# A change to a kernel

A Trainium2 kernel in raw Bass. Each change is traced through the code before it is run; then its result is given, and at the end why.

## The inputs

From the reference program:

~~~python
kernel_name = 'mk_flamingo_gated_d4_seqx_r8_39d388'
~~~

The reference program's inputs, by name, type and shape:

~~~text
x: float32 [32, 64, 128]
ctx_768: float32 [32, 64, 96]
g_xattn: float32 [4]
g_ffn: float32 [4]
L0_xattn_Wq: float32 [128, 128]
L0_xattn_bq: float32 [128]
L0_xattn_Wk: float32 [96, 128]
L0_xattn_bk: float32 [128]
L0_xattn_Wv: float32 [96, 128]
L0_xattn_bv: float32 [128]
L0_ffn_w_gate: float32 [512, 128]
L0_ffn_w_up: float32 [512, 128]
L0_ffn_w_down: float32 [128, 512]
L1_xattn_ln1_g: float32 [128]
L1_xattn_ln1_b: float32 [128]
L1_xattn_ln2_g: float32 [96]
L1_xattn_ln2_b: float32 [96]
L1_xattn_Wq: float32 [128, 128]
L1_xattn_bq: float32 [128]
L1_xattn_Wk: float32 [96, 128]
L1_xattn_bk: float32 [128]
L1_xattn_Wv: float32 [96, 128]
L1_xattn_bv: float32 [128]
L1_xattn_Wo: float32 [128, 128]
L1_xattn_bo: float32 [128]
L1_ffn_gate_w: float32 [16, 128]
L1_ffn_w1: float32 [16, 128, 128]
L1_ffn_w2: float32 [16, 128, 128]
L1_ffn_shared_gu: float32 [256, 128]
L1_ffn_shared_down: float32 [128, 128]
L2_xattn_Wq: float32 [128, 128]
L2_xattn_Wk: float32 [96, 128]
L2_xattn_Wv: float32 [96, 128]
L2_xattn_Wo: float32 [128, 128]
L2_xattn_bo: float32 [128]
L2_ffn_w_gate: float32 [128, 8]
L2_ffn_w1: float32 [8, 128, 256]
L2_ffn_w3: float32 [8, 128, 256]
L2_ffn_w2: float32 [8, 256, 128]
L3_xattn_w_q: float32 [128, 128]
L3_xattn_b_q: float32 [128]
L3_xattn_w_k: float32 [96, 128]
L3_xattn_b_k: float32 [128]
L3_xattn_w_v: float32 [96, 128]
L3_xattn_b_v: float32 [128]
L3_xattn_w_o: float32 [128, 128]
L3_xattn_b_o: float32 [128]
L3_ffn_Wg: float32 [8, 128]
L3_ffn_W1: float32 [8, 352, 128]
L3_ffn_W2: float32 [8, 352, 128]
L3_ffn_W3: float32 [8, 128, 352]
~~~

## The kernel

This version passes the check below. Parts that the changes do not touch are left out, as marked.

~~~python
from contextlib import ExitStack
import numpy as np
import concourse.bass as bass
from concourse import mybir
F32 = mybir.dt.float32
BF16 = mybir.dt.bfloat16
F32R = mybir.dt.float32r
U32 = mybir.dt.uint32
I32 = mybir.dt.int32
ALU = mybir.AluOpType
ACT = mybir.ActivationFunctionType
AX = mybir.AxisListType
P = 128
SEQS, LEN, DIM = 32, 64, 128
CTX = 96
TILES = SEQS * LEN // P
EPS = 1e-5
HEADS, HEAD = 16, 8
# ... lines 19 to 22 left out
ATT_DEPTH = 8
QFF_DEPTH = 6
C_IDENT, C_HEAD, C_VALUE, C_SEQ, C_IOTA, C_ABOVE, C_ROW, C_SPILL, C_END = 0, 128, 132, 260, 388, 428, 556, 572, 611
EXPERTS, BLOCKS = 8, 39
# ... lines 27 to 44 left out
        self.par = r % 2
        self.half = pair + r // 2
        self.least = least_pair * 2 + r
def tile_steps(eng, body, depth):
    def steps(pair, least, ends):
        for r in range(2):
            def at(d, r=r):
                tile = Tile(pair, r - d, least)
                if ends and not 0 <= tile.t < TILES:
                    return None
                return tile
            body(at)
    for pair in range((TILES + depth + 1) // 2):
        steps(pair, pair, True)
def build(nc, a, out):
    with ExitStack() as ctx:
        def sb(name, shape, dt=F32):
            return ctx.enter_context(nc.sbuf_tensor(name, shape, dt))
        def sem(name):
            return ctx.enter_context(nc.semaphore(name))
        x = sb("x", [P, TILES, DIM])
        const = sb("const", [P, C_END])
# ... lines 67 to 73 stand in the diff
        row_number = const[:, C_ROW:C_SPILL]
        spill_row = const[:, C_SPILL:C_END]
        ident16 = sb("ident16", [P, P], BF16)
        ones = sb("ones", [P, P])
        gates = sb("gates", [P, 8])
        att_w = sb("att_w", [P, 4, 4, P])
        att_col = sb("att_col", [P, 4, 2])
        att_row = sb("att_row", [1, 4, 2, P])
        ln_col = sb("ln_col", [P, 4])
        ctx_nat = sb("ctx_nat", [P, 2, P])
        ctx_norm = sb("ctx_norm", [P, 2, P])
# ... lines 85 to 93 left out
        nr_t = sb("nr_t", [P, 3, TILES])
        xn = sb("xn", [P, 2, P])
# ... lines 96 to 101 stand in the diff
        vz = sb("vz", [P, 4, 8, 2, 32])
        rinvT = sb("rinvT", [P, P])
# ... lines 104 to 111 stand in the diff
        bias_row = sb("bias_row", [P, P])
        value_col = sb("value_col", [P, 4])
# ... lines 114 to 133 left out
        v1 = xT
# ... lines 135 to 156 left out
        sg = sb("sg", [P, 2, 512])
# ... lines 158 to 161 left out
        w_up = w_block[:, 0:EXPERTS * 704].rearrange("p (e n) -> p e n", e=EXPERTS)
        w_down = w_block[:, EXPERTS * 704:].rearrange("p (e c n) -> p e c n", e=EXPERTS, c=3)
# ... lines 164 to 173 left out
        hits = sb("hits", [P, 2, TILES, EXPERTS])
        hit_pos = sb("hit_pos", [P, 2, TILES, EXPERTS])
# ... lines 176 to 182 stand in the diff
        slot = sb("slot", [P, 2, TILES], U32)
        ps = ctx.enter_context(nc.psum_tensor("ps", [P, 8, 512], F32))
        p_score = ps[:, 0:4, 0:256]
        p_o, p_sum = ps[:, 5, 0:P], ps[:, 5, P:2 * P]
        p_in = ps[:, 6, 0:256]
        p_v = ps[:, 7, 0:256]
# ... lines 189 to 194 left out
        ctx_loaded = [sem("ctx_loaded0"), sem("ctx_loaded1")]
        ln_link = sem("ln_link")
        xn_ready = sem("xn_ready")
        xnn_ready = sem("xnn_ready")
        row_done, row_copied, x_biased = sem("row_done"), sem("row_copied"), sem("x_biased")
        x_stats, ctx_stats, moe_stats = sem("x_stats"), sem("ctx_stats"), sem("moe_stats")
        in_turned, in_copied = sem("in_turned"), sem("in_copied")
        qk_projected, v_projected = sem("qk_projected"), sem("v_projected")
# ... lines 203 to 208 stand in the diff
        x_done = sem("x_done")
        qw_step, qw_rounded, qw_turned, qw_copied = sem("qw_step"), sem("qw_rounded"), sem("qw_turned"), sem("qw_copied")
# ... lines 211 to 261 left out
        for L, m in MOES.items():
# ... lines 263 to 269 left out
        for par in range(2):
# ... lines 271 to 277 left out
        def x_ready(eng, sub, tile=None):
# ... lines 279 to 285 left out
            else:
                base = {1: 0, 2: 16, 3: 32, 5: 48, 7: 64}[sub]
                eng.wait_ge(x_done, base + (TILES if tile is None else tile.t + 1))
        xn_base = {0: 0, 4: 16, 6: 32}
        x_done_base = {0: 0, 1: 16, 2: 32, 4: 48, 6: 64}
# ... lines 291 to 301 left out
        ATT = [Att(L) for L in range(4)]
        def free_again(eng, s, base, tile, lag, per=1):
            if base + per * (tile.least - lag + 1) > 0:
                eng.wait_ge(s, base + per * (tile.t - lag + 1))
        def att_sync(sp, A):
            def body(at):
                if (i := at(0)) is not None:
                    free_again(sp, in_turned, A.base, i, 2)
                    sp.dma_start(ctx_nat[:, i.par, 0:CTX], ctx_d[i.t]).then_inc(ctx_loaded[i.par], 16)
            tile_steps(sp, body, 0)
        def att_pool(pool, A):
            def body(at):
                if (i := at(0)) is not None:
                    pool.wait_ge(roots_ready, A.L - 1)
                    free_again(pool, in_turned, A.base, i, 2)
                    norm_tile(pool, A.sub, i)
                if (i := at(2)) is not None:
                    r = i.par
                    pool.wait_ge(in_turned, A.base + i.t + 1)
                    pool.wait_ge(row_copied, A.L + 1)
                    pool.tensor_tensor(x[:, i.t, :], x[:, i.t, :], bias_row[:, :], ALU.add).then_inc(x_biased, 1)
                    pool.wait_ge(qk_copied, A.base + i.t + 1)
                    free_again(pool, scored, A.base, i, 2)
                    pool.tensor_tensor(kx[:, r, :, :, :],
# ... lines 326 to 331 stand in the diff
                qff_scales(dve)
                dve.wait_ge(ctx_all_loaded, 16)
            else:
# ... lines 335 to 337 left out
                elif A.L == 2:
# ... lines 339 to 341 left out
                    combine(dve, BLOCK[2])
                    norm_roots(dve, 0, done=(roots_ready, 2))
# ... lines 344 to 349 stand in the diff
                linked_ln(dve, dve.tensor_tensor(second, second, rstd[:, 0, :], ALU.mult))
# ... lines 351 to 364 stand in the diff
                    else:
                        r = i.par
                        dve.tensor_scalar(xnn[:, r, :], x[:, i.t, :], moments[:, 0, i.t, 0:1], rstd[:, 2, bass.ds(i.t, 1)],
                                          ALU.subtract, ALU.mult)
# ... lines 369 to 438 stand in the diff
        ln_links = [0]
        def linked_ln(dve, ins):
# ... lines 441 to 443 left out
        def tile_stats(dve, i, base):
            dve.bn_stats(stats[:, 0, i.t, :], x[:, i.t, :]).then_inc(x_stats, 1)
# ... lines 446 to 449 left out
        def norm_roots(dve, first, last=None, done=None):
# ... lines 451 to 458 left out
            some = slice(first, last + 1)
            root, var, half, guess = rstd[:, some, :], nr_a[:, some, :], nr_t[:, some, :], nr_i[:, some, :]
            linked(dve.tensor_scalar(var, moments[:, some, :, 1], EPS, None, ALU.add))
            linked(dve.tensor_scalar(guess, var.bitcast(I32), 1, None, ALU.arith_shift_right))
            linked(dve.tensor_scalar(root.bitcast(I32), guess, -1.0, float(0x5F3759DF), ALU.mult, ALU.add))
            for n in range(3):
                linked(dve.tensor_tensor(half, var, root, ALU.mult))
                linked(dve.scalar_tensor_tensor(half, half, -0.5, root, ALU.mult, ALU.mult))
                ins = dve.scalar_tensor_tensor(root, half, 1.5, root, ALU.add, ALU.mult)
# ... lines 468 to 472 left out
        def norm_tile(eng, sub, i):
            eng.tensor_scalar(xn[:, i.par, :], x[:, i.t, :], moments[:, 0, i.t, 0:1], rstd[:, 0, bass.ds(i.t, 1)],
# ... lines 475 to 491 stand in the diff
                    free_again(act, v_projected, A.base, i, 2)
                    if A.L == 1:
# ... lines 494 to 506 stand in the diff
                    act.copy(oT[:, i.par, :], A.p_oT).then_inc(o_copied, 1)
# ... lines 508 to 637 stand in the diff
                qff_sum_tensor(pe)
            else:
                if A.L != 2:
# ... lines 641 to 647 stand in the diff
        p_hq = p16[:, 1024:1024 + 512]
        def qff_scales(dve):
# ... lines 650 to 655 left out
            linked(dve.tensor_reduce(q_sum[:, 0:3], q_nat[:, :, :], AX.X, ALU.add, apply_absolute_value=True))
            dve.wait_ge(qw_turned, 1)
            linked(dve.tensor_scalar(q_mean[:, 0:3], ps[:, 3, 0:3], 1.0 / (INNER * DIM), EPS, ALU.mult, ALU.max))
            linked(dve.reciprocal(q_scale[:, 0:3], q_mean[:, 0:3]))
            linked(dve.tensor_scalar(q_mean[:, 6:7], q_mean[:, 2:3], gates[:, 4:5], None, ALU.mult))
# ... lines 661 to 671 left out
        def qff_vector(dve):
# ... lines 673 to 675 left out
            def normalise(g):
                some = slice(4 * g, 4 * g + 4)
# ... lines 678 to 683 left out
                dve.reciprocal(q_top[:, 2, some], q_top[:, 1, some]).then_inc(xq_asked, 1)
            def quantise(g):
                dve.wait_ge(xq_scaled, g + 1)
                dve.tensor_scalar(xq[:, 4 * g:4 * g + 4, :], xn_all[:, 4 * g:4 * g + 4, :], -ROUND, None, ALU.add).then_inc(xq_ready, 1)
# ... lines 688 to 697 left out
            def body(at):
                if (i := at(5)) is not None:
                    dve.wait_ge(q_down, i.t + 1)
                    dve.wait_ge(hs_ready, 2 * i.t + 2)
                    dve.scalar_tensor_tensor(x[:, i.t, :], ps[:, Q_Y + i.par, 0:P], hs_down[:, bass.ds(i.t, 1)], x[:, i.t, :],
                                             ALU.mult, ALU.add).then_inc(x_done, 1)
# ... lines 704 to 709 left out
                if (i := at(1)) is not None:
                    r = i.par
                    dve.wait_ge(hid_ready, i.t + 1)
                    dve.tensor_reduce(hs_col[:, r, 0:1], hid[:, r, :], AX.X, ALU.max, apply_absolute_value=True).then_inc(hs_top, 1)
                if (i := at(6)) is not None:
                    dve.wait_ge(x_done, 16 + i.t + 1)
# ... lines 716 to 720 left out
                if (i := at(1)) is not None:
                    r = i.par
                    dve.wait_ge(hs_floor, i.t + 1)
                    dve.reciprocal(hs_inv[:, r:r + 1], hs_col[:, r, 1:2]).then_inc(hs_ready, 1)
                    dve.tensor_scalar(hs_down[:, bass.ds(i.t, 1)], hs_col[:, r, 1:2], q_mean[:, 6:7], None, ALU.mult).then_inc(hs_ready, 1)
            tile_steps(dve, body, QFF_DEPTH)
        def qff_pool(pool):
            def body(at):
                if (i := at(3)) is not None:
                    r = i.par
                    pool.wait_ge(hq_scaled, i.t + 1)
                    free_again(pool, hq_turned, 0, i, 2)
                    pool.tensor_scalar(hq[:, r, :], hq_t[:, r, :], -ROUND, None, ALU.add).then_inc(hq_ready, 1)
            tile_steps(pool, body, QFF_DEPTH)
        def qff_turn_weights(act):
            for n in range(3):
                act.wait_ge(qw_turned, n + 2)
                act.copy(qw[:, n, :], p16[:, 1024 * (n % 2):1024 * (n % 2) + 512]).then_inc(qw_copied, 1)
        def qff_scalar(act):
            def scale(g):
# ... lines 741 to 745 left out
            for g in range(4):
# ... lines 747 to 749 left out
                act.copy(xqT[:, 4 * g:4 * g + 4, :], p16[:, 1024 * (g % 2):1024 * (g % 2) + 512].rearrange("p (t q) -> p t q", q=P)).then_inc(xq_copied, 1)
            act.wait_ge(q_gu_ready, 1)
            def body(at):
                if (i := at(2)) is not None:
                    r = i.par
                    act.wait_ge(hs_ready, 2 * i.t + 2)
                    free_again(act, hq_ready, 0, i, 2)
                    act.activation(hq_t[:, r, :], hid[:, r, :], ACT.Identity, bias=round_col[:, 0:1], scale=hs_inv[:, r:r + 1]).then_inc(hq_scaled, 1)
                if (i := at(0)) is not None:
                    r = i.par
                    act.wait_ge(gu_ready, i.t + 1)
                    free_again(act, hid_ready, 0, i, 2)
                    act.activation(sil[:, r, :], ps[:, Q_G[r], :], ACT.Silu, scale=q_gu[:, i.t, 0:1]).then_inc(silu_done, 1)
                if (i := at(3)) is not None:
                    act.wait_ge(hq_turned, i.t + 1)
                    free_again(act, q_down, 0, i, 2)
                    act.copy(hqT[:, i.par, :, :], p_hq.rearrange("p (c q) -> p c q", q=P)).then_inc(hq_copied, 1)
# ... lines 767 to 780 left out
        def qff_tensor(pe):
# ... lines 782 to 791 left out
            def body(at):
                if (i := at(0)) is not None:
                    r = i.par
                    free_again(pe, hid_ready, 0, i, 2)
                    pe.matmul(ps[:, Q_G[r], :], xqT[:, i.t, :], qw[:, 0, :], start=True, stop=True)
                    pe.matmul(ps[:, Q_U[r], :], xqT[:, i.t, :], qw[:, 1, :], start=True, stop=True).then_inc(gu_ready, 1)
                if (i := at(4)) is not None:
                    r = i.par
                    pe.wait_ge(hq_copied, i.t + 1)
                    free_again(pe, x_done, 16, i, 2)
                    for c in range(4):
                        last = pe.matmul(ps[:, Q_Y + r, 0:P], hqT[:, r, c, :], qw[:, 2, P * c:P * c + P], start=(c == 0), stop=(c == 3))
                    last.then_inc(q_down, 1)
                if (i := at(3)) is not None:
                    pe.wait_ge(hq_ready, i.t + 1)
                    free_again(pe, hq_copied, 0, i, 1)
                    for c in range(4):
                        last = pe.transpose(p_hq[:, P * c:P * c + P], hq[:, i.par, P * c:P * c + P], ident16[:, :])
                    last.then_inc(hq_turned, 1)
# ... lines 811 to 839 left out
        def wait_free(eng, s, base, per, n, lag=2):
            if base + per * (n.least - lag + 1) > 0:
                eng.wait_ge(s, base + per * (n.n - lag + 1))
        def moe_sync(sp, M):
            sp.wait_ge(x_done, 32)
# ... lines 845 to 895 left out
        def moe_tensor(pe, M):
            L, nc_ = M.layer, len(M.pieces)
            ub, yb, sub = base_units[L], 4 * base_passes[L], 2 * L + 1
# ... lines 899 to 902 left out
            def body(n, more):
# ... lines 904 to 941 left out
        def moe_scalar(act, M):
# ... lines 943 to 945 left out
            def body(n, more):
                r = n.par
                up = L != 1 or (isinstance(n.n, int) and n.n == 0)
                for g in range(4):
                    for c, (off, size) in enumerate(M.pieces):
                        k = g * nc_ + c
                        act.wait_ge(units_up, ub + M.units * n.n + k + 1)
                        if up:
                            if ub + M.units * n.least + k - 1 > 0:
                                act.wait_ge(units_h, ub + M.units * n.n + k - 1)
                            act.activation(sg[0:size, k % 2, :], ps[0:size, BANK_G[k % 2], :], ACT.Silu).then_inc(units_silu, 1)
                        else:
                            wait_free_group(act, moe_y, yb, n, g, 2)
                            act.activation(h[0:size, g % 2, c, :], ps[0:size, BANK_G[k % 2], :], ACT.Silu).then_inc(units_h, 1)
                    if more and g == 1:
                        copy_weights(act, M, n.next())
                if more:
                    split_scalar(act, M, n.next())
# ... lines 964 to 993 left out
        def moe_vector(dve, M):
            L, nc_ = M.layer, len(M.pieces)
            ub, yb, sub = base_units[L], 4 * base_passes[L], 2 * L + 1
# ... lines 997 to 1000 left out
            for g in range(4):
                some = slice(4 * g, 4 * g + 4)
# ... lines 1003 to 1039 left out
            def body(n, more):
                up = L != 1 or (isinstance(n.n, int) and n.n == 0)
                def add(g):
# ... lines 1043 to 1045 left out
                    for j in range(4):
                        t = 4 * g + j
                        last = dve.scalar_tensor_tensor(x[:, t, :], ps[:, BANK_Y[g % 2], P * j:P * j + P], ew[:, t, bass.ds(n.n, 1)],
# ... lines 1049 to 1241 left out
        def blocks_tensor(pe, B):
# ... lines 1243 to 1263 left out
            if L == 3:
                for e in range(2, EXPERTS):
                    turn_expert(e)
                pe.wait_ge(w3_copied, EXPERTS)
# ... lines 1268 to 1271 left out
            def turn_rows(b):
# ... lines 1273 to 1275 left out
                pe.transpose(ps[:, BANK_X, 0:P], b_x[:, b % 6, NOTE:ROW], ident).then_inc(b_turned, 1)
# ... lines 1277 to 1327 left out
        def blocks_sync(sp, B):
# ... lines 1329 to 1331 left out
            def load_rows(b):
                sp.dma_start(b_x[:, b % 6, :], B.rows[P * b:P * b + P, :]).then_inc(b_loaded[b % 6], 16)
# ... lines 1334 to 1346 left out
        def blocks_pool(pool, B):
# ... lines 1348 to 1350 left out
            for t in range(TILES):
                for k in range(2):
                    to = bass.IndirectOffsetOnAxis(ap=slot[:, k, t:t + 1], axis=0)
                    pool.indirect_dma_start(B.rows, to, sent[:, t, :], None).then_inc(rows_placed, 16)
# ... lines 1355 to 1374 left out
        def setup_sync(sp):
# ... lines 1376 to 1380 left out
            def weights(L):
                for k, name in enumerate(NAMES[L]):
                    if name:
                        rows = P if k in (0, 3) else CTX
# ... lines 1385 to 1417 left out
        def setup_pool(pool):
# ... lines 1419 to 1427 left out
            pool.memset(ctx_norm[:, :, :], 0.0).then_inc(setup_pad, 1)
# ... lines 1429 to 1436 left out
        def setup_vector(dve):
            dve.wait_ge(const_loaded, 16)
            dve.wait_ge(setup_loaded, SETUP)
            dve.wait_ge(setup_pad, 1)
            dve.tensor_copy(ident16[:, :], ident).then_inc(setup_done, 1)
# ... lines 1442 to 1447 stand in the diff
            for L in (1, 3):
                ins = pool.tensor_scalar(value_bias[:, L, :], ones[:, :], value_col[:, L:L + 1], None, ALU.mult)
# ... lines 1450 to 1452 left out
        def _(sp):
            later = setup_sync(sp)
            sp.wait_ge(setup_pad, 1)
            att_sync(sp, ATT[0])
            later()
            sp.wait_ge(zero_ready, 2)
            for rows in (rows2, rows3):
                sp.dma_start(rows.rearrange("(p a) d -> p a d", p=P), empty[:, :, :]).then_inc(rows_zeroed, 16)
            sp.wait_ge(rows_zeroed, 32)
            sp.wait_ge(x_done, 32)
# ... lines 1463 to 1476 left out
        def _(pool):
# ... lines 1478 to 1481 left out
            for L in (2, 3):
                att_pool(pool, ATT[L])
                blocks_pool(pool, BLOCK[L])
        @block.scalar
        def _(act):
            act.wait_ge(setup_loaded, SETUP)
            act.activation(gates[:, :], gates[:, :], ACT.Tanh).then_inc(gates_done, 1)
            for L in range(4):
# ... lines 1490 to 1496 stand in the diff
                    qff_scalar(act)
                elif L == 1:
# ... lines 1499 to 1502 left out
        def _(pe):
# ... lines 1504 to 1506 left out
            for L in range(4):
# ... lines 1508 to 1514 stand in the diff
                    qff_prepare_tensor(pe)
                if L == 0:
                    qff_tensor(pe)
                elif L == 1:
# ... lines 1519 to 1562 left out
~~~

## The check

Each version is built for the chip and then run in the instruction-level simulator with its race detector on. The run must end, and the outputs must be finite and agree with the reference within bounds. A version can fail by a data race, a semaphore race, a deadlock, NaN or inf, wrong values, a read of memory that it has not written, or a refusal by the build. The simulator fills memory that was never written with NaN and refuses most reads of bytes that still belong to an earlier tile.

## Change 1, to the kernel above

~~~diff
--- before.py
+++ after.py
@@ -67,7 +67,6 @@
         ident = const[:, C_IDENT:C_HEAD]
         head_mask = const[:, C_HEAD:C_VALUE]
         value_mask = const[:, C_VALUE:C_VALUE + 64].rearrange("p (m c) -> p m c", m=2)
-        half_mask = value_mask[:, 0, 0:16]
         seq_mask = const[:, C_SEQ:C_IOTA]
         iota = const[:, C_IOTA:C_ABOVE]
         above = const[:, C_ABOVE:C_ROW]
@@ -96,6 +95,7 @@
         xnn = sb("xnn", [P, 2, P])
         inT = sb("inT", [P, 2, 2, P])
         ctxT = sb("ctxT", [P, TILES, P])
+        even_odd = sb("even_odd", [P, 2, 2, P])
         qT = sb("qT", [P, 2, P])
         kT = sb("kT", [P, 2, P])
         kx = sb("kx", [P, 2, 2, 4, LEN])
@@ -104,8 +104,8 @@
         top = sb("top", [P, 2, HEADS])
         prob = sb("prob", [P, 2, HEADS * LEN])
         probT = sb("probT", [P, 2, 8, P])
-        rsum = sb("rsum", [P, 2, HEADS])
-        rinv = sb("rinv", [P, 2, HEADS])
+        rsum = sb("rsum", [P, 2, 1])
+        rinv = sb("rinv", [P, 2, 1])
         rgate = sb("rgate", [P, 2])
         on = sb("on", [P, 2, P])
         oT = sb("oT", [P, 2, P])
@@ -176,7 +176,7 @@
         counted = sb("counted", [P, TILES * EXPERTS])
         runs = sb("runs", [P, 2, TILES, EXPERTS])
         blocks_of = sb("blocks_of", [P, 4, EXPERTS])
-        beyond = sb("beyond", [P, 40, EXPERTS])
+        beyond = sg[:, 0, 0:40 * EXPERTS].rearrange("p (b e) -> p b e", e=EXPERTS)
         owner_f = sb("owner_f", [P, 40])
         owner = sb("owner", [1, 40], I32)
         slot_f = sb("slot_f", [P, 2, TILES])
@@ -203,6 +203,7 @@
         qk_copied, v_copied = sem("qk_copied"), sem("v_copied")
         scored, top_ready, centered, exped = sem("scored"), sem("top_ready"), sem("centered"), sem("exped")
         p_turned, p_copied_act = sem("p_turned"), sem("p_copied_act")
+        split_cleared = sem("split_cleared")
         roots_ready, k_spread = sem("roots_ready"), sem("k_spread")
         attended, sum_inverted, normed = sem("attended"), sem("sum_inverted"), sem("normed")
         o_turned, o_copied, y_done = sem("o_turned"), sem("o_copied"), sem("y_done")
@@ -326,6 +327,11 @@
                                        kT[:, r, :].rearrange("p (b k) -> p b k", b=2).unsqueeze(2).broadcast_to([P, 2, 4, LEN]),
                                        head_mask.unsqueeze(1).unsqueeze(3).broadcast_to([P, 2, 4, LEN]), ALU.mult).then_inc(k_spread, 1)
             tile_steps(pool, body, 2)
+        def add_output(dve, A, i):
+            dve.wait_ge(y_done, A.obase + i.t + 1)
+            dve.wait_ge(x_biased, A.base + i.t + 1)
+            dve.scalar_tensor_tensor(x[:, i.t, :], A.p_y, gates[:, A.L:A.L + 1], x[:, i.t, :],
+                                     ALU.mult, ALU.add).then_inc(x_done, 1)
         def att_vector(dve, A):
             x_ready(dve, A.sub)
             if A.L == 0:
@@ -344,6 +350,9 @@
             dve.wait_ge(row_done, A.L + 1)
             dve.tensor_scalar(bias_row[:, :], ps[:, 7, 0:P], gates[:, A.L:A.L + 1], None, ALU.mult).then_inc(row_copied, 1)
             dve.wait_ge(row_copied, A.L + 1)
+            if A.multi:
+                heads_vector(dve, A)
+                return
             if A.L == 1:
                 second = moments[:, 2, :, 1]
                 linked_ln(dve, dve.tensor_tensor(second, moments[:, 0, :, 1], rstd[:, 0, :], ALU.mult))
@@ -351,14 +360,9 @@
                 norm_roots(dve, 2)
                 linked_ln(dve, dve.tensor_tensor(rstd[:, 2, :], rstd[:, 2, :], rstd[:, 0, :], ALU.mult))
             def body(at):
-                def add_output(i):
-                    dve.wait_ge(y_done, A.obase + i.t + 1)
-                    dve.wait_ge(x_biased, A.base + i.t + 1)
-                    dve.scalar_tensor_tensor(x[:, i.t, :], A.p_y, gates[:, A.L:A.L + 1], x[:, i.t, :],
-                                             ALU.mult, ALU.add).then_inc(x_done, 1)
                 if A.L == 1 and (i := at(A.y_at)) is not None:
-                    add_output(i)
-                if not A.multi and (i := at(0)) is not None:
+                    add_output(dve, A, i)
+                if (i := at(0)) is not None:
                     free_again(dve, in_turned, A.base, i, 2)
                     if A.L != 1:
                         norm_tile(dve, A.sub, i)
@@ -369,70 +373,63 @@
                         dve.tensor_scalar(ctx_norm[:, r, 0:CTX], ctx_all[:, i.t, :], moments[:, 1, i.t, 0:1],
                                           rstd[:, 1, bass.ds(i.t, 1)], ALU.subtract, ALU.mult).then_inc(xnn_ready, 1)
                 i, o = at(4), at(5)
-                if not A.multi:
-                    if i is not None:
-                        dve.wait_ge(scored, A.base + i.t + 1)
-                        free_again(dve, p_turned, A.base, i, 2)
-                        dve.scalar_tensor_tensor(prob[:, i.par, 0:P], ps[:, 0, 0:P], A.scale, seq_mask, ALU.mult, ALU.add).then_inc(top_ready, 1)
-                    if o is not None:
-                        dve.wait_ge(exped, A.base + o.t + 1)
-                        dve.reciprocal(rinv[:, o.par, 0:1], rsum[:, o.par, 0:1]).then_inc(sum_inverted, 1)
-                    if i is not None:
-                        dve.wait_ge(top_ready, A.base + i.t + 1)
-                        dve.tensor_reduce(top[:, i.par, 0:1], prob[:, i.par, 0:P], AX.X, ALU.max, negate=True).then_inc(centered, 1)
-                    if o is not None:
-                        dve.wait_ge(sum_inverted, A.base + o.t + 1)
-                        if A.L == 0:
-                            dve.tensor_scalar(rgate[:, o.par:o.par + 1], rinv[:, o.par, 0:1], gates[:, 0:1], None, ALU.mult).then_inc(normed, 1)
-                else:
-                    sc = p_score.rearrange("p g (n k) -> p g n k", k=LEN)
-                    if i is not None:
-                        r = i.par
-                        dve.wait_ge(scored, A.base + i.t + 1)
-                        tp = top[:, r, :].rearrange("p (g n) -> p g n", g=4)
-                        dve.tensor_reduce(tp, sc, AX.X, ALU.max).then_inc(top_ready, 1)
-                    if (y := at(A.y_at)) is not None:
-                        add_output(y)
-                if A.multi and i is not None:
-                    free_again(dve, p_turned, A.base2, i, 2, per=2)
+                if i is not None:
+                    dve.wait_ge(scored, A.base + i.t + 1)
+                    free_again(dve, p_turned, A.base, i, 2)
+                    dve.scalar_tensor_tensor(prob[:, i.par, 0:P], ps[:, 0, 0:P], A.scale, seq_mask, ALU.mult, ALU.add).then_inc(top_ready, 1)
+                if o is not None:
+                    dve.wait_ge(exped, A.base + o.t + 1)
+                    dve.reciprocal(rinv[:, o.par, 0:1], rsum[:, o.par, 0:1]).then_inc(sum_inverted, 1)
+                if i is not None:
                     dve.wait_ge(top_ready, A.base + i.t + 1)
-                    dve.tensor_tensor(prob[:, r, :].rearrange("p (g n k) -> p g n k", g=4, k=LEN), sc,
-                                      tp.unsqueeze(3).broadcast_to([P, 4, 4, LEN]), ALU.subtract).then_inc(centered, 1)
+                    dve.tensor_reduce(top[:, i.par, 0:1], prob[:, i.par, 0:P], AX.X, ALU.max, negate=True).then_inc(centered, 1)
+                if o is not None:
+                    dve.wait_ge(sum_inverted, A.base + o.t + 1)
+                    if A.L == 0:
+                        dve.tensor_scalar(rgate[:, o.par:o.par + 1], rinv[:, o.par, 0:1], gates[:, 0:1], None, ALU.mult).then_inc(normed, 1)
                 if (i := at(5)) is not None:
                     r = i.par
                     dve.wait_ge(attended, A.base + i.t + 1)
-                    if A.multi:
-                        dve.reciprocal(rinvT[:, :], p_sum).then_inc(sum_inverted, 1)
-                        free_again(dve, y_done, A.obase, i, 2)
-                        dve.wait_ge(sum_inverted, A.base + i.t + 1)
-                        dve.tensor_tensor(oT[:, r, :], p_o, rinvT[:, :], ALU.mult).then_inc(normed, 1)
+                    if A.L == 0:
+                        dve.wait_ge(normed, A.base + i.t + 1)
+                        dve.wait_ge(x_biased, A.base + i.t + 1)
+                        dve.scalar_tensor_tensor(x[:, i.t, :], ps[:, 5, 0:P], rgate[:, r:r + 1], x[:, i.t, :],
+                                                 ALU.mult, ALU.add).then_inc(x_done, 1)
                     else:
-                        if A.L == 0:
-                            dve.wait_ge(normed, A.base + i.t + 1)
-                            dve.wait_ge(x_biased, A.base + i.t + 1)
-                            dve.scalar_tensor_tensor(x[:, i.t, :], ps[:, 5, 0:P], rgate[:, r:r + 1], x[:, i.t, :],
-                                                     ALU.mult, ALU.add).then_inc(x_done, 1)
-                        else:
-                            free_again(dve, o_turned, A.obase, i, 2)
-                            dve.tensor_scalar(on[:, r, :], ps[:, 5, 0:P], rinv[:, r, 0:1], None, ALU.mult).then_inc(normed, 1)
+                        free_again(dve, o_turned, A.obase, i, 2)
+                        dve.tensor_scalar(on[:, r, :], ps[:, 5, 0:P], rinv[:, r, 0:1], None, ALU.mult).then_inc(normed, 1)
                 if (i := at(2)) is not None:
-                    r = i.par
                     dve.wait_ge(v_projected, A.base + i.t + 1)
-                    if A.multi:
-                        free_again(dve, attended, A.base, i, 4)
-                        for m in range(2):
-                            last = dve.tensor_tensor(vz[:, i.t % 4, :, m, 16 * m:16 * m + 16],
-                                                     A.p_v.rearrange("p (n m c) -> p n m c", m=2, c=16)[:, :, m, :],
-                                                     half_mask.unsqueeze(1).broadcast_to([P, 8, 16]), ALU.mult)
-                        last.then_inc(v_copied, 1)
-                    else:
-                        dve.tensor_copy(v1[:, i.t, :], p_v[:, 0:P]).then_inc(v_copied, 1)
-                if not A.multi and (i := at(2)) is not None:
+                    dve.tensor_copy(v1[:, i.t, :], p_v[:, 0:P]).then_inc(v_copied, 1)
+                if (i := at(2)) is not None:
                     dve.wait_ge(in_turned, A.base + i.t + 1)
                     dve.tensor_tensor(x[:, i.t, :], x[:, i.t, :], bias_row[:, :], ALU.add).then_inc(x_biased, 1)
                 if A.L == 0 and (i := at(0)) is not None:
                     dve.bn_stats(stats[:, 1, i.t, :], ctx_all[:, i.t, :]).then_inc(ctx_stats, 1)
                 if (i := at(A.y_at + 1)) is not None:
+                    dve.wait_ge(x_done, x_done_base[A.sub] + i.t + 1)
+                    tile_stats(dve, i, A.base)
+            tile_steps(dve, body, ATT_DEPTH)
+        def heads_vector(dve, A):
+            def body(at):
+                if (i := at(3)) is not None:
+                    tp = top[:, i.par, :].rearrange("p (g n) -> p g n", g=4)
+                    sc = p_score.rearrange("p g (n k) -> p g n k", k=LEN)
+                    dve.wait_ge(scored, A.base + i.t + 1)
+                    dve.tensor_reduce(tp, sc, AX.X, ALU.max).then_inc(top_ready, 1)
+                    free_again(dve, p_turned, A.base2, i, 2, per=2)
+                    dve.wait_ge(top_ready, A.base + i.t + 1)
+                    dve.tensor_tensor(prob[:, i.par, :].rearrange("p (g n k) -> p g n k", g=4, k=LEN), sc,
+                                      tp.unsqueeze(3).broadcast_to([P, 4, 4, LEN]), ALU.subtract).then_inc(centered, 1)
+                if (i := at(5)) is not None:
+                    dve.wait_ge(attended, A.base + i.t + 1)
+                    dve.reciprocal(rinvT[:, :], p_sum).then_inc(sum_inverted, 1)
+                    free_again(dve, y_done, A.obase, i, 2)
+                    dve.wait_ge(sum_inverted, A.base + i.t + 1)
+                    dve.tensor_tensor(oT[:, i.par, :], p_o, rinvT[:, :], ALU.mult).then_inc(normed, 1)
+                if (i := at(6)) is not None:
+                    add_output(dve, A, i)
+                if (i := at(7)) is not None:
                     dve.wait_ge(x_done, x_done_base[A.sub] + i.t + 1)
                     tile_stats(dve, i, A.base)
             tile_steps(dve, body, ATT_DEPTH)
@@ -475,17 +472,10 @@
                               ALU.subtract, ALU.mult).then_inc(xn_ready, 1)
         def att_scalar(act, A):
             def body(at):
-                def copy_probs(i, half):
-                    act.wait_ge(p_turned, A.base2 + 2 * i.t + half + 1)
-                    act.copy(probT[:, i.par, 4 * half:4 * half + 4, :],
-                             ps[:, 4, :].rearrange("p (m q) -> p m q", q=P)).then_inc(p_copied_act, 1)
                 if (i := at(5)) is not None:
                     free_again(act, attended, A.base, i, 2)
-                    if A.multi:
-                        copy_probs(i, 0)
-                    else:
-                        act.wait_ge(p_turned, A.base + i.t + 1)
-                        act.copy(probT[:, i.par, 0, :], ps[:, 4, 0:P]).then_inc(p_copied_act, 1)
+                    act.wait_ge(p_turned, A.base + i.t + 1)
+                    act.copy(probT[:, i.par, 0, :], ps[:, 4, 0:P]).then_inc(p_copied_act, 1)
                 if (i := at(1)) is not None:
                     r = i.par
                     act.wait_ge(in_turned, A.base + i.t + 1)
@@ -494,13 +484,9 @@
                         act.activation(inT[:, r, 0, :], p_in[:, 0:P], ACT.Identity, bias=ln_col[:, 1:2], scale=ln_col[:, 0:1])
                         act.activation(inT[:, r, 1, :], p_in[:, P:2 * P], ACT.Identity, bias=ln_col[:, 3:4],
                                        scale=ln_col[:, 2:3]).then_inc(in_copied, 1)
-                    elif A.multi:
-                        act.copy(inT[:, r, 0, :], p_in[:, 0:P]).then_inc(in_copied, 1)
                     else:
                         act.copy(inT[:, r, 0, :], p_in[:, 0:P])
                         act.copy(ctxT[:, i.t, :], p_in[:, P:2 * P]).then_inc(in_copied, 1)
-                if A.multi and (i := at(5)) is not None:
-                    copy_probs(i, 1)
                 if A.L == 1 and (i := at(6)) is not None:
                     act.wait_ge(o_turned, A.obase + i.t + 1)
                     free_again(act, y_done, A.obase, i, 2)
@@ -508,130 +494,159 @@
                 if (i := at(4)) is not None:
                     r = i.par
                     act.wait_ge(centered, A.base + i.t + 1)
-                    if A.multi:
-                        act.activation(prob[:, r, :], prob[:, r, :], ACT.Exp, scale=A.scale).then_inc(exped, 1)
-                    else:
-                        free_again(act, sum_inverted, A.base, i, 2)
-                        act.activation(prob[:, r, 0:P], prob[:, r, 0:P], ACT.Exp, bias=top[:, r, 0:1],
-                                       accum_out=rsum[:, r, 0:1]).then_inc(exped, 1)
+                    free_again(act, sum_inverted, A.base, i, 2)
+                    act.activation(prob[:, r, 0:P], prob[:, r, 0:P], ACT.Exp, bias=top[:, r, 0:1],
+                                   accum_out=rsum[:, r, 0:1]).then_inc(exped, 1)
                 if (i := at(2)) is not None:
                     r = i.par
                     act.wait_ge(qk_projected, A.base + i.t + 1)
                     free_again(act, scored, A.base, i, 2)
                     act.activation(qT[:, r, :], A.p_qk[:, 0:P], ACT.Identity, bias=att_col[:, A.L, 0:1])
-                    if A.multi:
-                        free_again(act, k_spread, A.mbase, i, 2)
                     act.activation(kT[:, r, :], A.p_qk[:, P:2 * P], ACT.Identity, bias=att_col[:, A.L, 1:2]).then_inc(qk_copied, 1)
+            tile_steps(act, body, ATT_DEPTH)
+        def heads_scalar(act, A):
+            def body(at):
+                def copy_probs(i, half):
+                    act.wait_ge(p_turned, A.base2 + 2 * i.t + half + 1)
+                    act.copy(probT[:, i.par, 4 * half:4 * half + 4, :],
+                             ps[:, 4, :].rearrange("p (m q) -> p m q", q=P)).then_inc(p_copied_act, 1)
+                if (i := at(4)) is not None:
+                    act.wait_ge(centered, A.base + i.t + 1)
+                    act.activation(prob[:, i.par, :], prob[:, i.par, :], ACT.Exp, scale=A.scale).then_inc(exped, 1)
+                if (i := at(2)) is not None:
+                    r = i.par
+                    act.wait_ge(qk_projected, A.base + i.t + 1)
+                    free_again(act, scored, A.base, i, 2)
+                    act.activation(qT[:, r, :], A.p_qk[:, 0:P], ACT.Identity, bias=att_col[:, A.L, 0:1])
+                    free_again(act, k_spread, A.mbase, i, 2)
+                    act.activation(kT[:, r, :], A.p_qk[:, P:2 * P], ACT.Identity, bias=att_col[:, A.L, 1:2]).then_inc(qk_copied, 1)
+                    act.wait_ge(v_projected, A.base + i.t + 1)
+                    free_again(act, attended, A.base, i, 4)
+                    act.copy(vz[:, i.t % 4, :, :, :].rearrange("p n m c -> p n (m c)").rearrange("p n (q c) -> p n q c", c=16)[:, :, 0:4:3, :],
+                             A.p_v.rearrange("p (n m c) -> p n m c", m=2, c=16)).then_inc(v_copied, 1)
+                if (i := at(4)) is not None:
+                    free_again(act, attended, A.base, i, 2)
+                    copy_probs(i, 0)
+                if (i := at(1)) is not None:
+                    act.wait_ge(in_turned, A.base + i.t + 1)
+                    free_again(act, qk_projected, A.base, i, 2)
+                    act.copy(inT[:, i.par, 0, :], p_in[:, 0:P]).then_inc(in_copied, 1)
+                if (i := at(4)) is not None:
+                    copy_probs(i, 1)
             tile_steps(act, body, ATT_DEPTH)
         def att_tensor(pe, A):
             wq, wk_, wv, wo = (att_w[:, A.L, n, :] for n in range(4))
             def body(at):
-                def project(i):
-                    r = i.par
-                    n = at(1) if A.multi else i
-                    pe.wait_ge(in_copied, A.base + (n.t + 1 if n is not None else TILES))
+                if (i := at(5)) is not None:
+                    pe.wait_ge(exped, A.base + i.t + 1)
+                    free_again(pe, p_copied_act, A.base, i, 1)
+                    pe.transpose(ps[:, 4, 0:P], prob[:, i.par, 0:P], ident).then_inc(p_turned, 1)
+                if A.L == 1 and (i := at(A.y_at)) is not None:
+                    pe.wait_ge(o_copied, A.obase + i.t + 1)
+                    free_again(pe, x_done, x_done_base[A.sub], i, 1)
+                    pe.matmul(A.p_y, oT[:, i.par, :], wo, start=True, stop=True).then_inc(y_done, 1)
+                if (i := at(1)) is not None:
+                    r = i.par
+                    if A.L == 1:
+                        pe.wait_ge(xnn_ready, i.t + 1)
+                    else:
+                        pe.wait_ge(xn_ready, xn_base[A.sub] + i.t + 1)
+                        pe.wait_ge(ctx_loaded[r], 16 * (i.half + 1))
+                    free_again(pe, in_copied, A.base, i, 1)
+                    pe.transpose(p_in[:, 0:P], (xnn if A.L == 1 else xn)[:, r, :], ident)
+                    pe.transpose(p_in[:, P:2 * P], (ctx_norm if A.L == 1 else ctx_nat)[:, r, :], ident).then_inc(in_turned, 1)
+                if A.L == 1 and (i := at(6)) is not None:
+                    pe.wait_ge(normed, A.base + i.t + 1)
+                    free_again(pe, o_copied, A.obase, i, 1)
+                    pe.transpose(A.p_oT, on[:, i.par, :], ident).then_inc(o_turned, 1)
+                if (i := at(2)) is not None:
+                    r = i.par
+                    pe.wait_ge(in_copied, A.base + i.t + 1)
                     free_again(pe, qk_copied, A.base, i, 1)
                     pe.matmul(A.p_qk[:, 0:P], wq, inT[:, r, 0, :], start=True, stop=True)
                     pe.matmul(A.p_qk[:, P:2 * P], wk_, inT[:, r, 1, :] if A.L == 1 else ctxT[:, i.t, :],
                               start=True, stop=True).then_inc(qk_projected, 1)
-                def project_values(i):
+                if (i := at(5)) is not None:
+                    pe.wait_ge(p_copied_act, A.base + i.t + 1)
+                    pe.wait_ge(v_copied, A.base + i.t + 1)
+                    free_again(pe, x_done if A.L == 0 else normed, A.base, i, 1)
+                    pe.matmul(ps[:, 5, 0:P], probT[:, i.par, 0, :], v1[:, i.t, :], start=True, stop=True).then_inc(attended, 1)
+                if (i := at(2)) is not None:
                     free_again(pe, v_copied, A.base, i, 1)
-                    if A.multi:
-                        for b in range(2):
-                            for j in range(2):
-                                last = pe.matmul(A.p_v[LEN * j:LEN * j + LEN, P * b:P * b + P], ctxT[:, i.t, LEN * b:LEN * b + LEN], wv,
-                                                 start=True, stop=True)
-                    else:
-                        last = pe.matmul(A.p_v[:, 0:P], inT[:, i.par, 1, :] if A.L == 1 else ctxT[:, i.t, :], wv, start=True, stop=True)
-                    last.then_inc(v_projected, 1)
+                    pe.matmul(A.p_v[:, 0:P], inT[:, i.par, 1, :] if A.L == 1 else ctxT[:, i.t, :], wv,
+                              start=True, stop=True).then_inc(v_projected, 1)
+                if (i := at(3)) is not None:
+                    pe.wait_ge(qk_copied, A.base + i.t + 1)
+                    free_again(pe, top_ready, A.base, i, 1)
+                    pe.matmul(ps[:, 0, 0:P], qT[:, i.par, :], kT[:, i.par, :], start=True, stop=True).then_inc(scored, 1)
+            att_row_tensor(pe, A, wo)
+            tile_steps(pe, body, ATT_DEPTH)
+        def heads_tensor(pe, A):
+            wq, wk_, wv, wo = (att_w[:, A.L, n, :] for n in range(4))
+            def body(at):
                 def turn_probs(i, half):
                     free_again(pe, p_copied_act, A.base2 + half, i, 1, per=2)
                     for m in range(4):
                         last = pe.transpose(ps[:, 4, P * m:P * m + P], prob[:, i.par, 512 * half + P * m:512 * half + P * m + P], ident)
                     last.then_inc(p_turned, 1)
-                if (i := at(5)) is not None:
-                    r = i.par
+                if (i := at(3)) is not None:
+                    r = i.par
+                    pe.wait_ge(qk_copied, A.base + i.t + 1)
+                    pe.wait_ge(k_spread, A.mbase + i.t + 1)
+                    free_again(pe, centered, A.base, i, 1)
+                    for b in range(2):
+                        for g in range(4):
+                            rows = slice(32 * g, 32 * g + 32)
+                            last = pe.matmul(ps[LEN * b:LEN * b + LEN, g, 0:256], qT[rows, r, LEN * b:LEN * b + LEN],
+                                             kx[rows, r, b, :, :].rearrange("p n k -> p (n k)"), start=True, stop=True)
+                    last.then_inc(scored, 1)
+                if (i := at(2)) is not None:
+                    pe.wait_ge(in_copied, A.base + i.t + 1)
+                    free_again(pe, qk_copied, A.base, i, 1)
+                    pe.matmul(A.p_qk[:, 0:P], wq, inT[:, i.par, 0, :], start=True, stop=True)
+                    pe.matmul(A.p_qk[:, P:2 * P], wk_, ctxT[:, i.t, :], start=True, stop=True).then_inc(qk_projected, 1)
+                    free_again(pe, v_copied, A.base, i, 1)
+                    for b in range(2):
+                        for j in range(2):
+                            last = pe.matmul(A.p_v[LEN * j:LEN * j + LEN, P * b:P * b + P], ctxT[:, i.t, LEN * b:LEN * b + LEN],
+                                             even_odd[:, A.L - 2, j, :], start=True, stop=True)
+                    last.then_inc(v_projected, 1)
+                if (i := at(4)) is not None:
                     pe.wait_ge(exped, A.base + i.t + 1)
-                    if A.multi:
-                        turn_probs(i, 0)
-                    else:
-                        free_again(pe, p_copied_act, A.base, i, 1)
-                        pe.transpose(ps[:, 4, 0:P], prob[:, r, 0:P], ident).then_inc(p_turned, 1)
-                if A.L >= 1 and (i := at(A.y_at)) is not None:
-                    if A.multi:
-                        pe.wait_ge(normed, A.base + i.t + 1)
-                    else:
-                        pe.wait_ge(o_copied, A.obase + i.t + 1)
+                    turn_probs(i, 0)
+                if (i := at(1)) is not None:
+                    pe.wait_ge(xn_ready, xn_base[A.sub] + i.t + 1)
+                    free_again(pe, qk_copied, A.base, i, 2)
+                    free_again(pe, in_copied, A.base, i, 1)
+                    pe.transpose(p_in[:, 0:P], xn[:, i.par, :], ident).then_inc(in_turned, 1)
+                if (i := at(6)) is not None:
+                    pe.wait_ge(normed, A.base + i.t + 1)
                     free_again(pe, x_done, x_done_base[A.sub], i, 1)
                     pe.matmul(A.p_y, oT[:, i.par, :], wo, start=True, stop=True).then_inc(y_done, 1)
-                if (i := at(1)) is not None:
-                    r = i.par
-                    if A.L == 1:
-                        pe.wait_ge(xnn_ready, i.t + 1)
-                    else:
-                        pe.wait_ge(xn_ready, xn_base[A.sub] + i.t + 1)
-                        if A.L == 0:
-                            pe.wait_ge(ctx_loaded[r], 16 * (i.half + 1))
-                    if A.multi:
-                        free_again(pe, qk_copied, A.base, i, 2)
-                    free_again(pe, in_copied, A.base, i, 1)
-                    last = pe.transpose(p_in[:, 0:P], (xnn if A.L == 1 else xn)[:, r, :], ident)
-                    if not A.multi:
-                        last = pe.transpose(p_in[:, P:2 * P], (ctx_norm if A.L == 1 else ctx_nat)[:, r, :], ident)
-                    last.then_inc(in_turned, 1)
-                if A.multi and (i := at(2)) is not None:
-                    project_values(i)
-                if A.multi and (i := at(5)) is not None:
-                    pe.wait_ge(p_copied_act, A.base2 + 2 * i.t + 1)
-                    turn_probs(i, 1)
-                if A.multi and (i := at(2)) is not None:
-                    project(i)
-                if A.L == 1 and (i := at(6)) is not None:
-                    pe.wait_ge(normed, A.base + i.t + 1)
-                    free_again(pe, o_copied, A.obase, i, 1)
-                    pe.transpose(A.p_oT, on[:, i.par, :], ident).then_inc(o_turned, 1)
-                if not A.multi and (i := at(2)) is not None:
-                    project(i)
                 if (i := at(5)) is not None:
                     r = i.par
-                    pe.wait_ge(p_copied_act, A.base2 + 2 * i.t + 2 if A.multi else A.base + i.t + 1)
+                    pe.wait_ge(p_copied_act, A.base2 + 2 * i.t + 2)
                     pe.wait_ge(v_copied, A.base + i.t + 1)
-                    if A.multi:
-                        free_again(pe, normed, A.base, i, 1)
-                        free_again(pe, x_done, x_done_base[A.sub], i, 1)
-                        for b in range(2):
-                            some = slice(LEN * b, LEN * b + LEN)
-                            for m in range(2):
-                                for g in range(4):
-                                    rows = slice(32 * g, 32 * g + 32)
-                                    pe.matmul(p_o[rows, some], vz[:, i.t % 4, 4 * b + g, m, :], probT[:, r, 2 * g + m, some],
-                                              start=(m == 0), stop=(m == 1))
+                    free_again(pe, normed, A.base, i, 1)
+                    for b in range(2):
+                        some = slice(LEN * b, LEN * b + LEN)
                         for m in range(2):
                             for g in range(4):
                                 rows = slice(32 * g, 32 * g + 32)
-                                last = pe.matmul(p_sum[rows, :], value_mask[:, m, :], probT[:, r, 2 * g + m, :],
-                                                 start=(m == 0), stop=(m == 1))
-                    else:
-                        free_again(pe, x_done if A.L == 0 else normed, A.base, i, 1)
-                        last = pe.matmul(ps[:, 5, 0:P], probT[:, r, 0, :], v1[:, i.t, :], start=True, stop=True)
+                                pe.matmul(p_o[rows, some], vz[:, i.t % 4, 4 * b + g, m, :], probT[:, r, 2 * g + m, some],
+                                          start=(m == 0), stop=(m == 1))
+                    for m in range(2):
+                        for g in range(4):
+                            rows = slice(32 * g, 32 * g + 32)
+                            last = pe.matmul(p_sum[rows, :], value_mask[:, m, :], probT[:, r, 2 * g + m, :],
+                                             start=(m == 0), stop=(m == 1))
                     last.then_inc(attended, 1)
-                if not A.multi and (i := at(2)) is not None:
-                    project_values(i)
-                if (i := at(3)) is not None:
-                    r = i.par
-                    pe.wait_ge(qk_copied, A.base + i.t + 1)
-                    if A.multi:
-                        pe.wait_ge(k_spread, A.mbase + i.t + 1)
-                    free_again(pe, centered if A.multi else top_ready, A.base, i, 1)
-                    if A.multi:
-                        for b in range(2):
-                            for g in range(4):
-                                rows = slice(32 * g, 32 * g + 32)
-                                last = pe.matmul(ps[LEN * b:LEN * b + LEN, g, 0:256], qT[rows, r, LEN * b:LEN * b + LEN],
-                                                 kx[rows, r, b, :, :].rearrange("p n k -> p (n k)"), start=True, stop=True)
-                    else:
-                        last = pe.matmul(ps[:, 0, 0:P], qT[:, r, :], kT[:, r, :], start=True, stop=True)
-                    last.then_inc(scored, 1)
+                if (i := at(4)) is not None:
+                    pe.wait_ge(p_copied_act, A.base2 + 2 * i.t + 1)
+                    turn_probs(i, 1)
+            att_row_tensor(pe, A, wo)
+            tile_steps(pe, body, ATT_DEPTH)
+        def att_row_tensor(pe, A, wo):
             x_ready(pe, A.sub)
             if A.L == 0:
                 pe.matmul(ps[:, 7, 0:P], ones[0:1, :], att_row[0:1, 0, 0, :], start=True, stop=True).then_inc(row_done, 1)
@@ -641,7 +656,6 @@
                     pe.matmul(ps[:, 7, 0:P], value_bias[:, A.L, :], wo, start=True, stop=False)
                 pe.matmul(ps[:, 7, 0:P], ones[0:1, :], att_row[0:1, A.L, 1, :], start=A.L == 2, stop=True).then_inc(row_done, 1)
             pe.wait_ge(row_copied, A.L + 1)
-            tile_steps(pe, body, ATT_DEPTH)
         Q_G, Q_U, Q_T, Q_Y = (0, 1), (2, 3), 4, 6
         p16 = ps[:, 4:6, :].rearrange("p b n -> p (b n)").bitcast(BF16)
         p_xq = p16[:, 0:P]
@@ -1442,6 +1456,12 @@
         def later_pool(pool):
             pool.wait_ge(later_loaded, LATER)
             pool.memset(vz[:, :, :, :, :], 0.0)
+            pool.memset(even_odd[:, :, :, :], 0.0).then_inc(split_cleared, 1)
+            pool.wait_ge(split_cleared, 1)
+            for L in range(2, 4):
+                for j in range(2):
+                    pool.tensor_copy(even_odd[:, L - 2, j, :].rearrange("p (a e c) -> p a e c", e=2, c=HEAD)[:, :, j, :],
+                                     att_w[:, L, 2, :].rearrange("p (a e c) -> p a e c", e=2, c=HEAD)[:, :, j, :])
             pool.memset(sent[:, :, NOTE - 1], 0.0)
             pool.tensor_copy(sent[:, :, 2], row_number)
             pool.tensor_scalar(sent[:, :, 5], row_number, float(TILES * P), None, ALU.add).then_inc(rows_numbered, 1)
@@ -1490,7 +1510,10 @@
                 if L == 1:
                     act.wait_ge(later_loaded, LATER)
                     act.wait_ge(later_done, 1)
-                att_scalar(act, ATT[L])
+                if L < 2:
+                    att_scalar(act, ATT[L])
+                else:
+                    heads_scalar(act, ATT[L])
                 if L == 0:
                     qff_turn_weights(act)
                 if L == 0:
@@ -1508,7 +1531,10 @@
                 if L == 1:
                     pe.wait_ge(later_loaded, LATER)
                     pe.wait_ge(later_done, 1)
-                att_tensor(pe, ATT[L])
+                if L < 2:
+                    att_tensor(pe, ATT[L])
+                else:
+                    heads_tensor(pe, ATT[L])
                 if L == 0:
                     pe.wait_ge(setup_done, 1)
                     x_ready(pe, 1)
~~~

### Trace

1. Hunks in order.
 - `half_mask` is removed. `even_odd` [P,2,2,P] is added in SBUF, 2 KiB per partition. `rsum`/`rinv` shrink to one column per parity.
 - `beyond` becomes a view of `sg[:, 0, 0:320]`. Semaphore `split_cleared` is new.
 - DVE: `add_output` moves out, `att_vector` keeps layers 0 and 1, and new `heads_vector` serves `A.multi` with stages 3, 5, 6, 7.
 - ACT: `att_scalar` loses its multi branches. New `heads_scalar` also evacuates `A.p_v` into `vz`.
 - PE: `att_tensor` is split, `heads_tensor` has a new stage order, and `att_row_tensor` holds the row matmuls.
 - Pool: `even_odd` is cleared and filled in `later_pool`.
 - The scalar and tensor block bodies dispatch L<2 to `att_*` and L≥2 to `heads_*`.

2. Does `even_odd` reproduce the masked values? Old code multiplied `p_v` by `half_mask`, 16 columns wide, so the 8-wide half depends on the partition half. New code runs rows `LEN*j` with `even_odd[:, A.L - 2, j, :]`, whose columns are kept only where `e == j` in `(a e c)`, 8·2·8 = 128. That places head parity j on partition half j, provided the mask constant has the same sense; its data is not printed. The `vz` target merges (m c) to 64, splits it to four 16s, and takes `0:4:3`, so q=0 and q=3: m=0 columns 0–15 and m=1 columns 16–31. These are the old targets, and the shape [P,8,2,16] equals that of the input.

3. Who writes `even_odd` first? The memset increments `split_cleared`, Pool waits for 1, then four copies fill it; `pool.wait_ge(later_loaded, LATER)` precedes them. The Trainium skill's GPSIMD page demands such a wait only across cores; here it is present in any case. PE waits `later_done` at L==1. The increment of `later_done` is left out. The `vz` memset sits on the same queue earlier and its consumers depend on that same semaphore. Nothing printed breaks it.

4. `beyond` over `sg`: 40·8 = 320 ≤ 512 columns. The SiLU writes in `moe_scalar` and the users of `beyond` in the block routing lie partly in left-out lines, so this remains undecided. `rsum` and `rinv` are indexed only with `0:1` in the printed lines, so the shrink holds.

5. Deadlock, for a middle step s (tile s-d at stage d).
 - PE order: scores(s-3), qk and v (s-2), turn0(s-4), input transpose(s-1), y(s-6), attended(s-5), turn1(s-4).
 - ACT order: exp(s-4), qk copy(s-2), v copy(s-2), probs0(s-4), input copy(s-1), probs1(s-4).
 - DVE order: max and centre(s-3), normalise(s-5), add(s-6), stats(s-7).
 - Scores need `qk_copied`(s-3) from ACT step s-1 and `centered`(s-4) from DVE step s-1. Projection needs `in_copied`(s-2), the ACT input copy of step s-1. Turn0 needs `exped`(s-4), first on ACT in step s. Every wait points to an earlier position, so there is no cycle.

6. The wait of `attended` on `x_done` has gone. Can PE write `p_o` while DVE reads `p_y`, if these share a bank? DVE adds tile s-6 after waiting for `attended`(s-5). The next attended, tile s-4, follows y(s-5) on PE, and y(s-5) has `free_again(pe, x_done, ..., i, 1)`, which requires tile s-6 added. y(s-6) itself waits `normed`(s-6). The order closes even with a shared bank.

7. Bank 4: turn0 of tile t waits `p_copied_act` at base2+2t, and turn1 waits base2+2t+1. ACT's copies increment once per half. PE never writes it during a read. Bank 7: the next v projection waits `v_copied` of the preceding tile, now incremented by ACT. `vz` reuse waits `attended` with lag 4 against four slots.

8. Bank 6 holds `p_in = ps[:, 6, 0:256]`. Where is `A.p_qk`? The line is left out, but the old waits constrain it.
 - Old multi `project` waited `in_copied` for `n = at(1)`, the tile after the one being projected. The data needed only tile s-2; waiting for s-1 keeps the p_qk write off ACT's read of `p_in`(s-1).
 - Old multi input transpose waited `free_again(pe, qk_copied, A.base, i, 2)`. `inT` reuse is already covered on ACT by `qk_projected`, so this wait serves to keep the `p_in` write off ACT's read of `p_qk`(s-3), the most recent projection in the old order.
 - Bank 7 does not fit: old PE wrote values there with no wait on the p_qk reader. Banks 0–3 do not fit either, because scores(s-3) followed project(s-2) with no wait on its reader. Bank 4's turn0 transposes and the bank 5 outputs also lacked such a wait. Bank 6, upper half, fits every wait.

9. Does the new order keep these two apart? Project(s-2) now precedes the input transpose(s-1). Project waits `in_copied`(s-2), which is the latest `p_in`, so that direction closes. The transpose keeps lag 2: for tile t = s-1 it waits base + t - 1, so tiles up to t-2 = s-3. The latest projection is s-2 = t-1, whose copy needs base + t. That wait is even redundant, since project already demanded `qk_copied`(s-3).

10. First trips of layer 2. At s=1 PE transposes tile 0 into bank 6, and ACT copies it. At s=2 PE writes `p_qk`(0), increments `qk_projected`, issues the four value matmuls, then transposes tile 1 into `p_in`. The transpose waits `xn_ready` for tile 1, `qk_copied` ≥ base+0, and `in_copied` ≥ base+1, all possibly met. Meanwhile ACT runs two activations reading `A.p_qk` for tile 0, and only then increments `qk_copied` to base+1. Nothing orders them.

11. Could another wait order it later? In a middle step turn0 lies between, waiting `exped`(s-4); ACT increments that before its qk reads, so it does not help. Turn0 also waits for copies of tile s-5, which belong to ACT's previous step. `xn_ready` comes from Pool, whose norm waits `in_turned` with lag 2, unrelated to the copy of s-2. The last trip, tile 15 at stage 1 beside tile 14 at stage 2, has the same gap. The Trainium skill's PSUM page says a TensorE write and a ScalarE read of one bank and quadrant at once raise a collision, even at disjoint columns.

12. Weighing: values, probabilities, output and deadlock close. Open is PE's transpose into bank 6 against ACT's read of `p_qk`, which meets from tile 1 of layer 2 onward. It rests on the inferred bank of `A.p_qk`, which the old waits support closely. The aliased `beyond` is a lesser, unseen risk of the same kind. The forecast is a data race by a PSUM bank conflict.

Verdict before the run: it fails with a data race (chance of passing: 25 in 100).

### Result

The version failed with a data race.

~~~text
PsumBankConflict: PSUM bank conflict (core 0): Activation READ(ps) and the earlier PE WRITE(ps) both use PSUM bank 6, partitions 0-31, and nothing orders them: the earlier instruction is PE instruction #1045 and engine Activation is only synchronized with PE instructions through #1040.
Prior Instruction I-5009 :  PE Matmult wait:S[in_copied]>=33 out=[dt.float32@ps_set+3072:[[4096, 128], [1, 128]]] in=[dt.float32@const_set:[[611, 128], [1, 128]], dt.float32@xn_set+128:[[256, 128], [1, 128]]] start_tensor_calc=True stop_tensor_calc=True is_transpose=True tile_size=(128, 128) tile_position=(0, 0)  update:S[in_turned]++1
Current Instruction I-2293 : ACT Activation wait:S[scored]>=31 out=[dt.float32@qT_set:[[256, 128], [1, 128]]] in=[dt.float32@ps_set+3328:[[4096, 128], [1, 128]], dt.float32@att_col_set+4:[[8, 128], [1, 1]], 1, 0] func=ActivationFunctionType.Identity 
~~~

## Trying a fix

Step 10 found it: bank 6, PE #1045 is tile 1's transpose (`in_copied` >= 33), against the activation reading +3328 (`scored` >= 31, tile 0). Lag 2 leaves tile 0's `qk_copied` unawaited; the repair needs lag 1, placed before the transpose.

~~~diff
--- before.py
+++ after.py
@@ -617,5 +617,5 @@
                 if (i := at(1)) is not None:
                     pe.wait_ge(xn_ready, xn_base[A.sub] + i.t + 1)
-                    free_again(pe, qk_copied, A.base, i, 2)
+                    free_again(pe, qk_copied, A.base, i, 1)
                     free_again(pe, in_copied, A.base, i, 1)
                     pe.transpose(p_in[:, 0:P], xn[:, i.par, :], ident).then_inc(in_turned, 1)
~~~

Tile t's transpose now waits for `qk_copied` >= base + t, so both activations on tile t-1 have read bank 6. PE projected t-1 earlier in the same step, and those activations need nothing from the coming transpose, so no cycle arises. The other direction holds through `in_copied`. The four value matmuls before #1045 raised no complaint about `even_odd`. What remains is mostly the aliased `beyond` and left-out lines, a moderate risk. Chance of passing: 85 in 100.

The patched version passed the check.

The check passed, so the order that the patch adds holds in the simulator; the patched version was not run on a chip. Lag 1 is a cure: PE's transpose of tile t can no longer overlap ACT's `A.p_qk` reads for tile t-1. All else in the change stays. The other place is the stage order: stage 1 before stage 2 again on PE, with the projection waiting for the newer tile's `in_copied`. `heads_scalar` would then also have to copy stage 1's input before its stage 2 activations; in its present order ACT would wait for `qk_projected` while PE waits for `in_copied`, a deadlock.

## Why change 1 failed

The deciding rule is stated by the message and by the Trainium skill's PSUM page: unordered accesses by two engines to one bank and quadrant conflict, even at disjoint columns.

In the kernel before the change, tile t was transposed before tile t-1 was projected, so lag 2 covered the latest projection; `project` then waited `in_copied` for `at(1)`.

By that page a chip that overlaps the two accesses raises `PSUM_COLLISION` and mostly returns wrong data to the reader.

The trace in hindsight. The forecast was right. Steps 9 and 10 decided it, and the message confirms both instructions and tiles.

Step 8 is false in one exclusion: "old PE wrote values there with no wait on the p_qk reader". In the old order the transpose, placed before `project_values`, had already waited for `qk_copied` through tile s-3; only stage 2's last trip (tile 15), with no tile at stage 1, lacked that wait. The bank itself was inferred, since the line that sets `A.p_qk` is left out; offset 3328 is 6·512+256, which settles it as bank 6.

Steps 3 and 4 rested on left-out lines, step 2 on unprinted mask data. The patched version keeps those parts and passed the simulator.

To carry over. When a software-pipelined PE body is reordered, recompute the lag of each `free_again` that keeps two regions of one PSUM bank apart: a lag of 2 that covered the latest projection falls one tile short once the next tile's projection is also issued before the transpose.
